# A change to a kernel

A Trainium2 kernel in Tile for eight cores. Each change is traced through the code before it is run; then its result is given, and at the end why.

## The inputs

From the reference program:

~~~python
kernel_name = 'mk_audio_tower_d1_tok_audfeat1024_r4_93ba7c'
~~~

The reference program's inputs, by name, type and shape, before any split over the cores:

~~~text
x: bfloat16 [32, 375, 256]
L0_tok_conv_w: bfloat16 [256, 256, 2]
L0_tok_conv_b: bfloat16 [256]
L0_tok_ln_gamma: bfloat16 [256]
L0_tok_ln_beta: bfloat16 [256]
L0_attn_W_q: bfloat16 [256, 256]
L0_attn_W_k: bfloat16 [256, 256]
L0_attn_W_v: bfloat16 [256, 256]
L0_attn_W_o: bfloat16 [256, 256]
L0_attn_W_down_kv: bfloat16 [256, 64]
L0_attn_W_up_k: bfloat16 [64, 256]
L0_attn_W_up_v: bfloat16 [64, 256]
L0_ffn_gate_w: bfloat16 [16, 256]
L0_ffn_Wg: bfloat16 [16, 1024, 256]
L0_ffn_Wu: bfloat16 [16, 1024, 256]
L0_ffn_Wd: bfloat16 [16, 256, 1024]
L0_ffn_Sg: bfloat16 [512, 256]
L0_ffn_Su: bfloat16 [512, 256]
L0_ffn_Sd: bfloat16 [256, 512]
~~~

## The kernel

This version passes the check below. Parts that the changes do not touch are left out, as marked.

~~~python
from concourse import mybir
import concourse.bass as bass
from concourse.masks import make_identity
from concourse.kernels.custom_comms.mesh import tile_mesh_einops_device
BF = mybir.dt.bfloat16
F16 = mybir.dt.float16
F32 = mybir.dt.float32
I32 = mybir.dt.int32
AF = mybir.ActivationFunctionType
AL = mybir.AluOpType
AX = mybir.AxisListType
SH = ("core_a", "core_b", "hbm")
G8 = [list(range(8))]
NB, T, D = 4, 188, 256
N = NB * T
CAP = 752
TS = [128] * 5 + [112]
EPS = 1e-5
ROW = 288
ITERS = 11
def input_shard_spec():
    return {
        "x": (SH, None, None),
        "L0_ffn_Wg": (SH, None, None),
        "L0_ffn_Wu": (SH, None, None),
        "L0_ffn_Wd": (SH, None, None),
    }
def kernel(tc, ins, outs):
# ... lines 29 to 31 left out
    PE, V, S, P = nc.tensor, nc.vector, nc.scalar, nc.gpsimd
    x = ins["x"]
    table = nc.dram_tensor("tok_table", [8 * 768, ROW // 2], I32)
    dense = nc.dram_tensor("dense_eo", [8 * 768, D], BF)
    fin = nc.dram_tensor("fin_all", [8 * 768, D], BF)
    with tc.sbuf_pool(name="cst", bufs=1) as cst, tc.sbuf_pool(name="wts", bufs=1) as wts:
        S.preload_act_table_set("natural_log_exp_and_others")
        identf = cst.tile([128, 128], F32, name="identf")
        make_identity(nc, identf[:])
        ident = cst.tile([128, 128], BF, name="ident")
        V.tensor_copy(ident[:], identf[:])
        halfI = cst.tile([128, 128], BF, name="halfI")
        V.tensor_scalar(halfI[:], identf[:], 0.5, None, AL.mult)
        ones1 = cst.tile([1, 128], BF, name="ones1")
        V.memset(ones1[:], 1.0)
        epsT = cst.tile([128, 1], F32, name="epsT")
        V.memset(epsT[:], EPS)
        def load_nat(name, src, a, w, eng):
            t = wts.tile([128, a, w], BF, name=name)
            eng.dma_start(out=t[:], in_=src.rearrange("(a p) w -> p a w", p=128))
            return t
        h2 = cst.tile([128, 6, D], F32, name="h2")
        xtab_i = cst.tile([128, 6, ROW // 2], I32, name="xtab")
        P.memset(xtab_i[:, 5, :], 0)
        xtab = xtab_i[:].bitcast(BF)
        xnT = cst.tile([128, 2, 768], BF, name="xnT")
        h2T = cst.tile([128, 2, 768], F32, name="h2T")
        rs2 = cst.tile([128, 6], F32, name="rs2")
        gwT = cst.tile([128, 2, 16], F32, name="gwT")
        scw = cst.tile([128, 94], F32, name="scw")
        bones = cst.tile([128, 128], BF, name="bones")
        tri = cst.tile([128, 128], BF, name="tri")
# ... lines 64 to 66 left out
        P.affine_select(out=tri[:], in_=bones[:], pattern=[[1, 128]], compare_op=AL.is_gt, fill=0.0, base=0, channel_multiplier=-1)
        iot = cst.tile([128, 768], F16, name="iot")
        P.iota(iot[:], pattern=[[1, 768]], base=0, channel_multiplier=0, allow_small_or_imprecise_dtypes=True)
        sval = cst.tile([128, 6], F32, name="sval")
        P.iota(sval[:], pattern=[[128, 6]], base=0, channel_multiplier=1, allow_small_or_imprecise_dtypes=True)
        ones94 = cst.tile([128, 94], BF, name="ones94")
        P.memset(ones94[:], 1.0)
        kv = cst.tile([128, 3], F32, name="kv")
        P.iota(kv[:], pattern=[[1, 3]], base=1, channel_multiplier=0, allow_small_or_imprecise_dtypes=True)
        rc_i = cst.tile([128, 3], I32, name="rc_i")
# ... lines 77 to 79 left out
        with tc.sbuf_pool(name="pa", bufs=1) as pa, tc.sbuf_pool(name="pw", bufs=3) as pw, \
                tc.psum_pool(name="psA", bufs=1) as ps:
            def sm_():
                return ps.tile([128, 512], F32, name="s", bufs=4)
            def mm():
                return ps.tile([128, 512], F32, name="m", bufs=3)
            def mb():
                return ps.tile([128, 1024], BF, name="m", bufs=3)
            def om():
                return ps.tile([128, 512], F32, name="o", bufs=1)
            cw = pa.tile([128, 2, 512], BF, name="cw")
            nc.sync.dma_start(out=cw[:], in_=ins["L0_tok_conv_w"].rearrange("(a p) i k -> p a (i k)", p=128))
            vec3 = pa.tile([1, 3, 256], BF, name="vec3")
            for i, nme in enumerate(("L0_tok_conv_b", "L0_tok_ln_gamma", "L0_tok_ln_beta")):
                P.dma_start(out=vec3[:, i, :], in_=ins[nme].rearrange("(p f) -> p f", p=1))
            xt = pa.tile([128, 6, 512], BF, name="xt")
# ... lines 96 to 121 left out
            wup = wts.tile([64, 2, 256], BF, name="wup")
# ... lines 123 to 126 left out
            gw = wts.tile([16, 256], BF, name="gw")
# ... lines 128 to 136 left out
            wc = pa.tile([128, 4, 256], BF, name="wc")
# ... lines 138 to 148 left out
            gb = pa.tile([128, 512], F32, name="gb")
# ... lines 150 to 152 left out
            xT = pa.tile([128, 6, 4, 128], BF, name="xT")
            for t in range(6):
                n = TS[t]
                pt = ps.tile([128, 1024], BF, name="s", bufs=4)
# ... lines 157 to 163 left out
            wkv = pa.tile([128, 2, 256], BF, name="wkv")
            P.tensor_tensor(wkv[:], wk[:], wv[:], AL.add)
            wkvT = pa.tile([128, 2, 256], BF, name="wkvT")
# ... lines 167 to 172 left out
            wlT = pa.tile([64, 256], BF, name="wlT")
# ... lines 174 to 177 left out
            wqp = pa.tile([128, 2, 4, 4, 32], BF, name="wqp")
            wkp = pa.tile([128, 2, 4, 4, 32], BF, name="wkp")
            P.memset(wqp[:], 0.0)
            P.memset(wkp[:], 0.0)
            wvp = pa.tile([128, 2, 256], BF, name="wvp")
# ... lines 183 to 189 left out
            gwf = pa.tile([16, 256], F32, name="gwf")
            gsum = pa.tile([16, 1], F32, name="gsum")
            V.tensor_scalar(gwf[:], gw[:], 1.0, None, AL.mult, AL.add, accum_out=gsum[:])
            gm = pa.tile([16, 1], F32, name="gm")
# ... lines 194 to 199 left out
            dec = pa.tile([128, 2, T], F32, name="dec")
# ... lines 201 to 208 left out
            onesk = pa.tile([128, 2], F32, name="onesk")
# ... lines 210 to 214 left out
            zT = pa.tile([128, 2, NB, 192], BF, name="zT")
            P.memset(zT[:, :, :, 188:192], 0.0)
            VA = []
            for b in range(NB):
                va = pa.tile([128, 16, 17], BF, name=f"va{b}")
                vb = pa.tile([128, 8, 2, 17], BF, name=f"vb{b}")
                P.memset(va[:, :, 16:17], 1.0)
                P.memset(vb[:], 0.0)
                for hf in range(2):
                    r = slice(64 * hf, 64 * hf + 64)
                    P.tensor_copy(vb[r, :, hf, 16:17], onesk[r, 1:2].unsqueeze(1).broadcast_to([64, 8, 1]))
                VA.append((va, vb))
            rcall = pa.tile([128, NB, 2, 2, 8], F32, name="rcall")
            P.memset(rcall[:], 1.0)
            lgp = pa.tile([128, 6, 16], F32, name="lgp")
            P.memset(lgp[:, 5, :], 0.0)
            fac = pa.tile([128, 192], BF, name="fac")
            facf = pa.tile([128, 192], F32, name="facf")
            P.iota(facf[:], pattern=[[1, 192]], base=-128, channel_multiplier=0, allow_small_or_imprecise_dtypes=True)
            S.activation(facf[:], facf[:], AF.Abs)
            S.activation(fac[:], facf[:], AF.Exp, scale=-0.01)
            h = pa.tile([128, 6, D], F32, name="h")
            z = pa.tile([128, 6, D], BF, name="z")
            def stats(src, n, rs):
                st = pw.tile([128, 6], F32, name="st", bufs=6)
                ag = pw.tile([128, 2], F32, name="ag", bufs=6)
                lv = pw.tile([128, 1], F32, name="lv", bufs=6)
                V.bn_stats(st[0:n], src)
                V.bn_aggr(ag[0:n], st[0:n])
                S.activation(lv[0:n], ag[0:n, 1:2], AF.Ln, bias=epsT[0:n])
                S.activation(rs, lv[0:n], AF.Exp, scale=-0.5)
                return ag
            rsT = pa.tile([128, 2, 6], F32, name="rsT")
            def tok_conv(t, pc):
                n = TS[t]
                PE.matmul(pc[0:n, 0:256], lhsT=ones1[:, 0:n], rhs=vec3[:, 0, :], start=True, stop=False, skip_group_check=True)
                for kt in range(4):
                    ih = kt % 2
                    PE.matmul(pc[0:n, 0:256], lhsT=xT[:, t, kt, 0:n], rhs=wc[:, kt, :], start=False, stop=False, skip_group_check=True)
                    PE.matmul(pc[0:n, ih * 128:ih * 128 + 128], lhsT=xT[:, t, kt, 0:n], rhs=halfI[:], start=False, stop=(kt == 3), skip_group_check=True)
            def tok_z(t):
                n = TS[t]
                pz = mb()
                for i in range(2):
                    PE.transpose(pz[:, i * 128:i * 128 + n], z[0:n, t, i * 128:i * 128 + 128], ident[0:n, 0:n])
                g = t * 128
                while g < t * 128 + n:
                    b = g // T
                    e = min(t * 128 + n, (b + 1) * T)
                    S.copy(zT[:, :, b, g - b * T:e - b * T],
                           pz[:, 0:256].rearrange("p (i c) -> p i c", i=2)[:, :, g - t * 128:e - t * 128])
                    g = e
            def tok(*grp):
                pcs, ags = {}, {}
                for t in grp:
                    pcs[t] = sm_()[:, 0:256]
                    tok_conv(t, pcs[t])
                for t in grp:
                    ags[t] = stats(pcs[t][0:TS[t]], TS[t], rsT[0:TS[t], 0, t:t + 1])
                for t in grp:
                    n = TS[t]
                    V.scalar_tensor_tensor(h[0:n, t, :], pcs[t][0:n], ags[t][0:n, 0:1], gb[0:n, 0:256], AL.subtract, AL.mult)
                for t in grp:
                    n = TS[t]
                    V.scalar_tensor_tensor(h[0:n, t, :], h[0:n, t, :], rsT[0:n, 0, t:t + 1], gb[0:n, 256:512], AL.mult, AL.add)
                for t in grp:
                    ags[t] = stats(h[0:TS[t], t, :], TS[t], rsT[0:TS[t], 1, t:t + 1])
                for t in grp:
                    n = TS[t]
                    V.tensor_scalar(z[0:n, t, :], h[0:n, t, :], ags[t][0:n, 0:1], rsT[0:n, 1, t:t + 1], AL.subtract, AL.mult)
                for t in grp:
                    tok_z(t)
            zero = cst.tile([128, 1536], BF, name="zero")
            P.tensor_scalar(zero[:], xT[:, 0:3, :, :].rearrange("p a b c -> p (a b c)"), 0.0, None, AL.mult)
            for i in range(8):
                nc.sync.dma_start(
                    out=dense[i * 768:(i + 1) * 768, :].rearrange("(p a) d -> p (a d)", p=128),
                    in_=zero[:],
                )
            oT = pa.tile([128, 2, N], BF, name="oT")
            QT, KT, Q2, K2 = [], [], [], []
            def qkv(b):
                qt = pa.tile([128, 4, T], BF, name=f"qt{b}")
                kt_ = pa.tile([128, 4, 192], BF, name=f"kt{b}")
                q2 = pa.tile([128, 4, T], BF, name=f"q2{b}")
                k2 = pa.tile([128, 4, 192], BF, name=f"k2{b}")
                va, vb = VA[b]
                QT.append(qt)
                KT.append(kt_)
                Q2.append(q2)
                K2.append(k2)
                for gp in range(2):
                    gs = slice(gp * 2, gp * 2 + 2)
                    pq, pk = mm(), mm()
                    for gi in range(2):
                        g = gp * 2 + gi
                        for i in range(2):
                            PE.matmul(pq[:, gi * T:(gi + 1) * T], lhsT=wqp[:, i, g, :, :].rearrange("p j d -> p (j d)"), rhs=zT[:, i, b, 0:T], start=(i == 0), stop=(i == 1))
                    for gi in range(2):
                        g = gp * 2 + gi
                        for i in range(2):
                            PE.matmul(pk[:, gi * 192:(gi + 1) * 192], lhsT=wkp[:, i, g, :, :].rearrange("p j d -> p (j d)"), rhs=zT[:, i, b, :], start=(i == 0), stop=(i == 1))
                    S.copy(qt[:, gs, :].rearrange("p a b -> p (a b)"), pq[:, 0:2 * T])
                    V.tensor_copy(kt_[:, gs, :].rearrange("p a b -> p (a b)"), pk[:, 0:384])
                    P.tensor_tensor(q2[:, gs, :], qt[:, gs, :], fac[:, 0:T].unsqueeze(1).broadcast_to([128, 2, T]), AL.mult)
                    P.tensor_tensor(k2[:, gs, :], kt_[:, gs, :], fac[:].unsqueeze(1).broadcast_to([128, 2, 192]), AL.mult)
                pv = mm()
                for i in range(2):
                    PE.matmul(pv[:, 0:256], lhsT=zT[:, i, b, 0:128], rhs=wvp[:, i, :], start=(i == 0), stop=(i == 1))
                for hf in range(2):
                    for i in range(2):
                        PE.matmul(pv[64 * hf:64 * hf + 64, 256:512], lhsT=zT[:, i, b, 128:192], rhs=wvp[:, i, :], start=(i == 0), stop=(i == 1), skip_group_check=True)
                S.copy(va[:, :, 0:16], pv[:, 0:256].rearrange("p (h d) -> p h d", h=16))
                for hf in range(2):
                    r = slice(64 * hf, 64 * hf + 64)
                    (V.tensor_copy if hf else S.copy)(vb[r, :, hf, 0:16], pv[r, 256:512].rearrange("p (m f d) -> p m f d", m=8, f=2)[:, :, hf, :])
            def scores(b, hh):
                qt, kt_, q2, k2 = QT[b], KT[b], Q2[b], K2[b]
                Pt = []
                for u in range(3):
                    su_ = [sm_(), sm_()]
                    for gi in range(2):
                        g = hh * 2 + gi
                        c = gi * T
                        if u < 2:
                            for (kk, qq, q0, q1) in ((kt_, qt, 0, 128), (k2, q2, 128, T)):
                                for bank in range(2):
                                    r = slice(32 * (u * 2 + bank), 32 * (u * 2 + bank) + 16)
                                    PE.matmul(su_[bank][:, c + q0:c + q1], lhsT=kk[r, g, 0:128], rhs=qq[r, g, q0:q1], start=True, stop=True, skip_group_check=True)
                        else:
                            for (kk, qq, q0, q1) in ((k2, q2, 0, 128), (kt_, qt, 128, T)):
                                for bank in range(2):
                                    for hf in range(2):
                                        r = slice(32 * (bank * 2 + hf), 32 * (bank * 2 + hf) + 16)
                                        PE.matmul(su_[bank][64 * hf:64 * hf + 64, c + q0:c + q1], lhsT=kk[r, g, 128:192], rhs=qq[r, g, q0:q1], start=True, stop=True, skip_group_check=True)
                    q0, q1 = (0, 128) if u < 2 else (128, T)
                    pe_ = pw.tile([128, 4, T], BF, name=f"pp{u}")
                    for bank in range(2):
                        sv = su_[bank][:, 0:2 * T].rearrange("p (b q) -> p b q", b=2)[:, :, q0:q1]
                        V.tensor_tensor(sv, sv, dec[:, u // 2, q0:q1].unsqueeze(1).broadcast_to([128, 2, q1 - q0]), AL.mult)
                        S.activation(pe_[:, 2 * bank:2 * bank + 2, :].rearrange("p a q -> p (a q)"), su_[bank][:, 0:2 * T], AF.Exp, scale=1.0 / 16)
                    Pt.append(pe_)
                return Pt
            def pv_out(b, hh, Pt):
                va, vb = VA[b]
                o = om()
                for gi in range(2):
                    g = hh * 2 + gi
                    for m in range(2):
                        for (qi, q0, q1) in ((0, 0, 128), (1, 128, T)):
                            n = q1 - q0
                            c0 = qi * 136 + (gi * 4 + 2 * m) * 17
                            PE.matmul(o[0:n, c0:c0 + 34], lhsT=Pt[2][:, m * 2 + gi, q0:q1], rhs=vb[:, g * 2 + m, :, :].rearrange("p f d -> p (f d)"), start=True, stop=False, skip_group_check=True)
                            for f in range(2):
                                PE.matmul(o[0:n, c0 + 17 * f:c0 + 17 * f + 17], lhsT=Pt[m][:, f * 2 + gi, q0:q1], rhs=va[:, g * 4 + 2 * m + f, :], start=False, stop=True, skip_group_check=True)
                on = pw.tile([128, 2, 128], BF, name="on")
                pt = mb()
                for (qi, n) in ((0, 128), (1, 60)):
                    ov = o[0:n, qi * 136:qi * 136 + 136].rearrange("p (h d) -> p h d", d=17)
                    rc = rcall[0:n, b, hh, qi, :]
                    V.reciprocal(rc, ov[:, :, 16])
                    V.tensor_tensor(on[0:n, qi, :].rearrange("p (h d) -> p h d", d=16), ov[:, :, 0:16],
                                    rc.unsqueeze(2).broadcast_to([n, 8, 16]), AL.mult)
                    PE.transpose(pt[:, qi * 128:qi * 128 + n], on[0:n, qi, :], ident[0:n, 0:n])
                S.copy(oT[:, hh, b * T:(b + 1) * T], pt[:, 0:T])
            agp = {}
            def post_a(t):
                n = TS[t]
                pw_ = mm()
                for i in range(2):
                    PE.matmul(pw_[0:n, 0:256], lhsT=oT[:, i, t * 128:t * 128 + n], rhs=wo[:, i, :], start=(i == 0), stop=(i == 1))
                V.tensor_tensor(h2[0:n, t, :], pw_[0:n, 0:256], h[0:n, t, :], AL.add)
                agp[t] = stats(h2[0:n, t, :], n, rs2[0:n, t:t + 1])
            def post_b(t):
                n = TS[t]
                ph = mm()
                for i in range(2):
                    PE.transpose(ph[:, i * 128:i * 128 + n], h2[0:n, t, i * 128:i * 128 + 128], identf[0:n, 0:n])
                S.copy(h2T[:, :, t * 128:t * 128 + n], ph[:, 0:256].rearrange("p (i c) -> p i c", i=2)[:, :, 0:n])
                for i in range(2):
                    PE.matmul(ph[0:n, 256:272], lhsT=h2T[:, i, t * 128:t * 128 + n], rhs=gwT[:, i, :], start=(i == 0), stop=(i == 1))
                V.tensor_scalar(lgp[0:n, t, :], ph[0:n, 256:272], rs2[0:n, t:t + 1], None, AL.mult)
                V.tensor_scalar(xtab[0:n, t, 0:256], h2[0:n, t, :], agp[t][0:n, 0:1], rs2[0:n, t:t + 1], AL.subtract, AL.mult)
            def post_c(t):
                n = TS[t]
                pt = mb()
                for i in range(2):
                    PE.transpose(pt[:, i * 128:i * 128 + n], xtab[0:n, t, i * 128:i * 128 + 128], ident[0:n, 0:n])
                S.copy(xnT[:, :, t * 128:t * 128 + n], pt[:, 0:256].rearrange("p (i c) -> p i c", i=2)[:, :, 0:n])
            mx = pa.tile([128, 6], F32, name="mx")
            sm = pa.tile([128, 6], F32, name="sm")
            wt = pa.tile([128, 6, 16], F32, name="wt")
            wtT = pa.tile([16, N], F32, name="wtT")
            def gate(t0, t1):
                nt = t1 - t0
                V.tensor_reduce(mx[:, t0:t1], lgp[:, t0:t1, :], AX.X, AL.max)
                V.tensor_tensor(wt[:, t0:t1, :], lgp[:, t0:t1, :], mx[:, t0:t1].unsqueeze(2).broadcast_to([128, nt, 16]), AL.subtract)
                S.activation(wt[:, t0:t1, :], wt[:, t0:t1, :], AF.Exp)
                V.tensor_reduce(sm[:, t0:t1], wt[:, t0:t1, :], AX.X, AL.add)
                V.reciprocal(sm[:, t0:t1], sm[:, t0:t1])
                V.tensor_tensor(wt[:, t0:t1, :], wt[:, t0:t1, :], sm[:, t0:t1].unsqueeze(2).broadcast_to([128, nt, 16]), AL.mult)
                pt = mm()
                w = 0
                for t in range(t0, t1):
                    n = TS[t]
                    PE.transpose(pt[0:16, w:w + n], wt[0:n, t, :], identf[0:n, 0:n])
                    w += n
                S.copy(wtT[:, t0 * 128:t0 * 128 + w], pt[0:16, 0:w])
                P.tensor_copy(xtab[:, t0:t1, 256:288].bitcast(F32), wt[:, t0:t1, :])
            def post(tiles):
                for t in tiles:
                    post_a(t)
                for t in tiles:
                    post_b(t)
            tok(0, 1)
            qkv(0)
            Pt = scores(0, 0)
            tok(2)
            pv_out(0, 0, Pt)
            Pt = scores(0, 1)
            qkv(1)
            pv_out(0, 1, Pt)
            Pt = scores(1, 0)
            tok(3, 4)
            post((0,))
            pv_out(1, 0, Pt)
            Pt = scores(1, 1)
            qkv(2)
            pv_out(1, 1, Pt)
            Pt = scores(2, 0)
            tok(5)
            post((1,))
            pv_out(2, 0, Pt)
            Pt = scores(2, 1)
            qkv(3)
            pv_out(2, 1, Pt)
            Pt = scores(3, 0)
            post((2, 3))
            pv_out(3, 0, Pt)
            Pt = scores(3, 1)
            gate(0, 4)
            for t in range(4):
                post_c(t)
            pv_out(3, 1, Pt)
            post((4, 5))
            gate(4, 6)
            bad = pa.tile([128, 2], BF, name="bad")
            scrf = pa.tile([128, 2, 128], BF, name="scrf")
            rcf = rcall[:].rearrange("p b x q h -> p (b x q h)")
            V.tensor_scalar(scrf[:, 0, :], rcf, 1e-25, None, AL.is_ge, AL.add, accum_out=bad[:, 0:1])
            V.tensor_scalar(scrf[:, 1, :], rcf, 1e25, None, AL.is_le, AL.add, accum_out=bad[:, 1:2])
            onec = pa.tile([128, 1], BF, name="onec")
            P.memset(onec[:], 1.0)
            pf = mm()
            PE.matmul(pf[0:1, 0:2], lhsT=onec[:], rhs=bad[:], start=True, stop=True)
            fl = pa.tile([1, 4], F32, name="fl")
            V.tensor_scalar(fl[:, 0:2], pf[0:1, 0:2], 128 * 128 - 0.5, None, AL.is_ge, AL.add, accum_out=fl[:, 2:3])
            fli = pa.tile([1, 1], I32, name="fli")
            V.tensor_copy(fli[:], fl[:, 2:3])
            ok = nc.values_load(fli[0:1, 0:1], engines=(mybir.EngineType.Pool, mybir.EngineType.Activation, mybir.EngineType.PE, mybir.EngineType.DVE))
            with tc.If(ok < 2):
                with tc.sbuf_pool(name="px", bufs=1) as px:
                    for b in range(NB):
                        va, vb = VA[b]
                        for (qi, q0, n) in ((0, 0, 128), (1, 128, 60)):
                            sx = px.tile([128, 16, T], F32, name="sx")
                            for hp in range(8):
                                p1 = mm()
                                for k in range(2):
                                    hd = hp * 2 + k
                                    g, jj = hd // 4, hd % 4
                                    r = slice(32 * jj, 32 * jj + 16)
                                    PE.matmul(p1[0:n, k * T:(k + 1) * T], lhsT=QT[b][r, g, q0:q0 + n], rhs=KT[b][r, g, 0:T], start=True, stop=True, skip_group_check=True)
                                V.tensor_tensor(sx[0:n, hp * 2:hp * 2 + 2, :], p1[0:n, 0:2 * T].rearrange("p (a k) -> p a k", a=2),
                                                dec[0:n, qi, :].unsqueeze(1).broadcast_to([n, 2, T]), AL.mult)
                            xm = px.tile([128, 3, 16], F32, name="xm")
                            V.tensor_reduce(xm[0:n, 0, :], sx[0:n], AX.X, AL.max)
                            V.tensor_tensor(sx[0:n], sx[0:n], xm[0:n, 0, :].unsqueeze(2).broadcast_to([n, 16, T]), AL.subtract)
                            xp = px.tile([128, 16, T], BF, name="xp")
                            S.activation(xp[0:n], sx[0:n], AF.Exp, scale=1.0 / 16)
                            V.tensor_reduce(xm[0:n, 1, :], xp[0:n], AX.X, AL.add)
                            V.reciprocal(xm[0:n, 2, :], xm[0:n, 1, :])
                            pT = px.tile([128, 16, 128], BF, name="pT")
                            pB = px.tile([128, 8, 128], BF, name="pB")
                            for q in range(2):
                                p2 = mb()
                                for k in range(8):
                                    PE.transpose(p2[:, k * 128:k * 128 + n], xp[0:n, q * 8 + k, 0:128], ident[0:n, 0:n])
                                S.copy(pT[:, q * 8:q * 8 + 8, 0:n], p2[:].rearrange("p (k c) -> p k c", k=8)[:, :, 0:n])
                            p3 = mb()
                            for f in range(2):
                                for m in range(8):
                                    PE.transpose(p3[64 * f:64 * f + 60, m * 128:m * 128 + n], xp[0:n, m * 2 + f, 128:T], ident[0:n, 0:n])
                            for f in range(2):
                                S.copy(pB[64 * f:64 * f + 60, :, 0:n], p3[64 * f:64 * f + 60, :].rearrange("p (k c) -> p k c", k=8)[:, :, 0:n])
                            p4 = mm()
                            for hd in range(16):
                                m, f = hd // 2, hd % 2
                                PE.matmul(p4[0:n, hd * 16:hd * 16 + 16], lhsT=pT[:, hd, 0:n], rhs=va[:, hd, 0:16], start=True, stop=False, skip_group_check=True)
                                PE.matmul(p4[0:n, hd * 16:hd * 16 + 16], lhsT=pB[64 * f:64 * f + 60, m, 0:n], rhs=vb[64 * f:64 * f + 60, m, f, 0:16], start=False, stop=True, skip_group_check=True)
                            xo = px.tile([128, 256], BF, name="xo")
                            V.tensor_tensor(xo[0:n].rearrange("p (h d) -> p h d", d=16), p4[0:n, 0:256].rearrange("p (h d) -> p h d", d=16),
                                            xm[0:n, 2, :].unsqueeze(2).broadcast_to([n, 16, 16]), AL.mult)
                            p5 = mb()
                            for i in range(2):
                                PE.transpose(p5[:, i * 128:i * 128 + n], xo[0:n, i * 128:i * 128 + 128], ident[0:n, 0:n])
                            S.copy(oT[:, :, b * T + q0:b * T + q0 + n], p5[:, 0:256].rearrange("p (i q) -> p i q", i=2)[:, :, 0:n])
                    for t in range(6):
                        post((t,))
                        if t < 4:
                            post_c(t)
                    gate(0, 3)
                    gate(3, 6)
            tile_mesh_einops_device(
                tc, scw[:], wtT[:],
                rearrange="R (S e) (c t) -> S (e R c) t", sizes=dict(e=2, c=8),
                replica_groups=G8, strict_dest=True, stream="a",
            )
            for t in (4, 5):
                post_c(t)
            tile_mesh_einops_device(
                tc, table[:, :].rearrange("(r t p) f -> r t p f", r=8, t=6), xtab_i[:],
                repeat="R p t f -> S R t p f", replica_groups=G8, stream="b",
            )
        with tc.sbuf_pool(name="pb", bufs=1) as pb, tc.sbuf_pool(name="pq", bufs=3) as pq, \
                tc.psum_pool(name="psB", bufs=1, reuse_waits="tile") as ps:
            def mm():
                return ps.tile([128, 512], F32, name="m", bufs=8)
            def mb():
                return ps.tile([128, 1024], BF, name="m", bufs=8)
            evac = [0]
            def tr(name, src, ka, kb):
                dst = pb.tile([128, kb, ka * 128], BF, name=name)
                per = 8 // ka if ka <= 8 else 1
                for b0 in range(0, kb, per):
                    nb = min(per, kb - b0)
                    pt = mb()
                    for bb in range(nb):
                        for a in range(ka):
                            PE.transpose(pt[:, (bb * ka + a) * 128:(bb * ka + a + 1) * 128], src[:, a, (b0 + bb) * 128:(b0 + bb + 1) * 128], ident[:])
                    S.copy(dst[:, b0:b0 + nb, :].rearrange("p a b -> p (a b)"), pt[:, 0:nb * ka * 128])
                return dst
            sgT = tr("sgT", sg, 4, 2)
            suT = tr("suT", su, 4, 2)
            sdT = tr("sdT", sd, 2, 4)
            def glu(name, gT, uT, xTr, ni):
                hT = pb.tile([128, ni, CAP], BF, name=name)
                for i in range(ni):
                    for c in range(2):
                        pg, pu = mm(), mm()
                        for (pp, ww) in ((pg, gT), (pu, uT)):
                            for k in range(2):
                                PE.matmul(pp[:, 0:376], lhsT=ww[:, k, i * 128:i * 128 + 128], rhs=xTr[:, k, c * 376:c * 376 + 376], start=(k == 0), stop=(k == 1))
                        gg = pq.tile([128, 376], BF, name="gg")
                        S.activation(gg[:], pg[:, 0:376], AF.Gelu)
                        V.tensor_tensor(hT[:, i, c * 376:c * 376 + 376], pu[:, 0:376], gg[:], AL.mult)
                return hT
            hS = glu("hS", sgT, suT, xnT, 4)
            for t in range(6):
                n = TS[t]
                pd = mm()
                for i in range(4):
                    PE.matmul(pd[0:n, 0:256], lhsT=hS[:, i, t * 128:t * 128 + n], rhs=sdT[:, i, :], start=(i == 0), stop=(i == 3))
                V.tensor_tensor(h2[0:n, t, :], pd[0:n, 0:256], h2[0:n, t, :], AL.add)
            wT = []
            for e in range(2):
                wT.append((tr(f"wgT{e}", wge[e], 8, 2), tr(f"wuT{e}", wue[e], 8, 2), tr(f"wdT{e}", wde[e], 2, 8)))
            lo = pb.tile([128, 1], F32, name="lo")
            cand = pb.tile([128, 3], F32, name="cand")
            V.memset(lo[:], 0.0)
            V.tensor_scalar(cand[:], kv[:], 0.25, None, AL.mult)
            for it in range(ITERS):
                step = 0.25 ** (it + 1)
                cnt = pq.tile([128, 3], BF, name="cnt")
                for k in range(3):
                    scr = pq.tile([128, 94], BF, name="scr")
# ... lines 591 to 593 left out
                base = pq.tile([128, 3], F32, name="base")
                V.tensor_scalar(base[:], kv[:], step * 0.25, lo[:], AL.mult, AL.add)
                nn = pq.tile([128, 1], F32, name="nn")
                sc3 = pq.tile([128, 3], F32, name="sc3")
                V.tensor_scalar(sc3[:], pc[:, 0:3], CAP - 0.5, None, AL.is_ge, AL.add, accum_out=nn[:])
                if it + 1 < ITERS:
                    ncand = pq.tile([128, 3], F32, name="cand2")
                    V.scalar_tensor_tensor(ncand[:], nn[:].broadcast_to([128, 3]), step, base[:], AL.mult, AL.add)
                    cand = ncand
                nlo = pq.tile([128, 1], F32, name="lo2")
                V.scalar_tensor_tensor(nlo[:], nn[:], step, lo[:], AL.mult, AL.add)
                lo = nlo
            cum = pb.tile([128, 94], F32, name="cum")
            cumt = pb.tile([128, 94], F32, name="cumt")
            gt = pb.tile([128, 94], BF, name="gt")
            ge = pb.tile([128, 94], BF, name="ge")
            sel = pb.tile([128, 94], BF, name="sel")
            tt = pb.tile([128, 94], BF, name="tt")
            cgt = pb.tile([128, 2], BF, name="cgt")
            hi = pb.tile([128, 1], F32, name="hi")
# ... lines 614 to 622 left out
            quota = pb.tile([128, 1], F32, name="quota")
# ... lines 624 to 627 left out
            cntb = pb.tile([128, 1], BF, name="cntb")
# ... lines 629 to 631 left out
            off = pb.tile([128, 1], F32, name="off")
            V.tensor_copy(off[:], po[:, 0:1])
            Gx = pb.tile([128, 96], F16, name="Gx")
            V.tensor_scalar(Gx[:, 0:94], cum[:], off[:], None, AL.add)
            V.tensor_copy(Gx[:, 94:96], rc_i[:, 1:3])
            end = pb.tile([128, 1], F32, name="end")
            V.tensor_scalar(end[:], cum[:, 93:94], off[:], None, AL.add)
            A1 = pb.tile([128, 768], F16, name="A1")
            V.tensor_scalar(A1[:], iot[:], off[:], None, AL.is_ge)
            A = pb.tile([128, 768], F16, name="A")
            V.scalar_tensor_tensor(A[:], iot[:], end[:], A1[:], AL.is_lt, AL.mult)
            idx = pb.tile([128, 12], I32, name="idx")
            for e in range(2):
                jj = pb.tile([128, 6], F32, name=f"jj{e}")
                rcb = pb.tile([128, 6, 2], F32, name=f"rcb{e}")
                for hf in range(2):
# ... lines 648 to 652 left out
                    cmp = pq.tile([128, 3, 94], BF, name="cmp")
# ... lines 654 to 658 left out
            xg_i = pb.tile([128, 12, ROW // 2], I32, name="xg")
# ... lines 660 to 670 left out
            wsl = pb.tile([128, 12], F32, name="wsl")
            eo = pb.tile([128, 12, D], BF, name="eo")
            for e in range(2):
                gT, uT, dT = wT[e]
                xgT = pb.tile([128, 2, 768], BF, name=f"xgT{e}")
# ... lines 676 to 703 left out
            recvs = [pb.tile([128, 8, 3, D], BF, name=f"recv{c}") for c in range(2)]
            evs = [pb.tile([128, 8, 3, D], BF, name=f"ev{c}") for c in range(2)]
            ress = [pb.tile([128, 3, D], BF, name=f"res{c}") for c in range(2)]
            P.memset(ress[1][:, 2, :], 0.0)
            dv = dense[:, :].rearrange("(s t p) d -> s t p d", s=8, t=6)
            for c in range(2):
                with tc.collective(replica_groups=G8, shared_outs=[recvs[c][:]], sems=1, stream=f"a{c}") as cc:
# ... lines 711 to 713 left out
                    for si in scat:
                        tc.add_manual_dep(snd, si.ins.name, mybir.DependencyInfo(mybir.DependencyClass.Sync, mybir.DependencyReason.DATA), reason="scattered rows")
# ... lines 716 to 735 left out
~~~

## The check

Each version is built for the chip and then run in the instruction-level simulator with its race detector on. The run must end, and the outputs must be finite and agree with the reference within bounds. A version can fail by a data race, a semaphore race, a deadlock, NaN or inf, wrong values, a read of memory that it has not written, or a refusal by the build. The simulator fills memory that was never written with NaN and refuses most reads of bytes that still belong to an earlier tile. Tile gives a tile its slot at its first write; tiles of one tag take their slots in the order in which the code first writes them, while other ready work may be reordered; a deadlock over slots is found when the kernel is built.

## Change 1, to the kernel above

~~~diff
--- before.py
+++ after.py
@@ -282,8 +282,6 @@
                 for t in grp:
                     n = TS[t]
                     V.tensor_scalar(z[0:n, t, :], h[0:n, t, :], ags[t][0:n, 0:1], rsT[0:n, 1, t:t + 1], AL.subtract, AL.mult)
-                for t in grp:
-                    tok_z(t)
             zero = cst.tile([128, 1536], BF, name="zero")
             P.tensor_scalar(zero[:], xT[:, 0:3, :, :].rearrange("p a b c -> p (a b c)"), 0.0, None, AL.mult)
             for i in range(8):
@@ -293,31 +291,28 @@
                 )
             oT = pa.tile([128, 2, N], BF, name="oT")
             QT, KT, Q2, K2 = [], [], [], []
-            def qkv(b):
-                qt = pa.tile([128, 4, T], BF, name=f"qt{b}")
-                kt_ = pa.tile([128, 4, 192], BF, name=f"kt{b}")
-                q2 = pa.tile([128, 4, T], BF, name=f"q2{b}")
-                k2 = pa.tile([128, 4, 192], BF, name=f"k2{b}")
+            for b in range(NB):
+                QT.append(pa.tile([128, 4, T], BF, name=f"qt{b}"))
+                KT.append(pa.tile([128, 4, 192], BF, name=f"kt{b}"))
+                Q2.append(pa.tile([128, 4, T], BF, name=f"q2{b}"))
+                K2.append(pa.tile([128, 4, 192], BF, name=f"k2{b}"))
+            def qk(b, gp):
+                gs = slice(gp * 2, gp * 2 + 2)
+                pq, pk = mm(), mm()
+                for gi in range(2):
+                    g = gp * 2 + gi
+                    for i in range(2):
+                        PE.matmul(pq[:, gi * T:(gi + 1) * T], lhsT=wqp[:, i, g, :, :].rearrange("p j d -> p (j d)"), rhs=zT[:, i, b, 0:T], start=(i == 0), stop=(i == 1))
+                S.copy(QT[b][:, gs, :].rearrange("p a b -> p (a b)"), pq[:, 0:2 * T])
+                for gi in range(2):
+                    g = gp * 2 + gi
+                    for i in range(2):
+                        PE.matmul(pk[:, gi * 192:(gi + 1) * 192], lhsT=wkp[:, i, g, :, :].rearrange("p j d -> p (j d)"), rhs=zT[:, i, b, :], start=(i == 0), stop=(i == 1))
+                V.tensor_copy(KT[b][:, gs, :].rearrange("p a b -> p (a b)"), pk[:, 0:384])
+                P.tensor_tensor(Q2[b][:, gs, :], QT[b][:, gs, :], fac[:, 0:T].unsqueeze(1).broadcast_to([128, 2, T]), AL.mult)
+                P.tensor_tensor(K2[b][:, gs, :], KT[b][:, gs, :], fac[:].unsqueeze(1).broadcast_to([128, 2, 192]), AL.mult)
+            def vproj(b):
                 va, vb = VA[b]
-                QT.append(qt)
-                KT.append(kt_)
-                Q2.append(q2)
-                K2.append(k2)
-                for gp in range(2):
-                    gs = slice(gp * 2, gp * 2 + 2)
-                    pq, pk = mm(), mm()
-                    for gi in range(2):
-                        g = gp * 2 + gi
-                        for i in range(2):
-                            PE.matmul(pq[:, gi * T:(gi + 1) * T], lhsT=wqp[:, i, g, :, :].rearrange("p j d -> p (j d)"), rhs=zT[:, i, b, 0:T], start=(i == 0), stop=(i == 1))
-                    for gi in range(2):
-                        g = gp * 2 + gi
-                        for i in range(2):
-                            PE.matmul(pk[:, gi * 192:(gi + 1) * 192], lhsT=wkp[:, i, g, :, :].rearrange("p j d -> p (j d)"), rhs=zT[:, i, b, :], start=(i == 0), stop=(i == 1))
-                    S.copy(qt[:, gs, :].rearrange("p a b -> p (a b)"), pq[:, 0:2 * T])
-                    V.tensor_copy(kt_[:, gs, :].rearrange("p a b -> p (a b)"), pk[:, 0:384])
-                    P.tensor_tensor(q2[:, gs, :], qt[:, gs, :], fac[:, 0:T].unsqueeze(1).broadcast_to([128, 2, T]), AL.mult)
-                    P.tensor_tensor(k2[:, gs, :], kt_[:, gs, :], fac[:].unsqueeze(1).broadcast_to([128, 2, 192]), AL.mult)
                 pv = mm()
                 for i in range(2):
                     PE.matmul(pv[:, 0:256], lhsT=zT[:, i, b, 0:128], rhs=wvp[:, i, :], start=(i == 0), stop=(i == 1))
@@ -328,53 +323,51 @@
                 for hf in range(2):
                     r = slice(64 * hf, 64 * hf + 64)
                     (V.tensor_copy if hf else S.copy)(vb[r, :, hf, 0:16], pv[r, 256:512].rearrange("p (m f d) -> p m f d", m=8, f=2)[:, :, hf, :])
-            def scores(b, hh):
+            def score(b, hh, u):
                 qt, kt_, q2, k2 = QT[b], KT[b], Q2[b], K2[b]
-                Pt = []
-                for u in range(3):
-                    su_ = [sm_(), sm_()]
+                su_ = [sm_(), sm_()]
+                near = [(kt_, qt, 0, 128), (k2, q2, 128, T)] if u < 2 else [(kt_, qt, 128, T), (k2, q2, 0, 128)]
+                for (kk, qq, q0, q1) in near:
                     for gi in range(2):
                         g = hh * 2 + gi
                         c = gi * T
-                        if u < 2:
-                            for (kk, qq, q0, q1) in ((kt_, qt, 0, 128), (k2, q2, 128, T)):
-                                for bank in range(2):
-                                    r = slice(32 * (u * 2 + bank), 32 * (u * 2 + bank) + 16)
-                                    PE.matmul(su_[bank][:, c + q0:c + q1], lhsT=kk[r, g, 0:128], rhs=qq[r, g, q0:q1], start=True, stop=True, skip_group_check=True)
-                        else:
-                            for (kk, qq, q0, q1) in ((k2, q2, 0, 128), (kt_, qt, 128, T)):
-                                for bank in range(2):
-                                    for hf in range(2):
-                                        r = slice(32 * (bank * 2 + hf), 32 * (bank * 2 + hf) + 16)
-                                        PE.matmul(su_[bank][64 * hf:64 * hf + 64, c + q0:c + q1], lhsT=kk[r, g, 128:192], rhs=qq[r, g, q0:q1], start=True, stop=True, skip_group_check=True)
-                    q0, q1 = (0, 128) if u < 2 else (128, T)
-                    pe_ = pw.tile([128, 4, T], BF, name=f"pp{u}")
-                    for bank in range(2):
-                        sv = su_[bank][:, 0:2 * T].rearrange("p (b q) -> p b q", b=2)[:, :, q0:q1]
-                        V.tensor_tensor(sv, sv, dec[:, u // 2, q0:q1].unsqueeze(1).broadcast_to([128, 2, q1 - q0]), AL.mult)
-                        S.activation(pe_[:, 2 * bank:2 * bank + 2, :].rearrange("p a q -> p (a q)"), su_[bank][:, 0:2 * T], AF.Exp, scale=1.0 / 16)
-                    Pt.append(pe_)
-                return Pt
-            def pv_out(b, hh, Pt):
+                        for bank in range(2):
+                            if u < 2:
+                                r = slice(32 * (u * 2 + bank), 32 * (u * 2 + bank) + 16)
+                                PE.matmul(su_[bank][:, c + q0:c + q1], lhsT=kk[r, g, 0:128], rhs=qq[r, g, q0:q1], start=True, stop=True, skip_group_check=True)
+                            else:
+                                for hf in range(2):
+                                    r = slice(32 * (bank * 2 + hf), 32 * (bank * 2 + hf) + 16)
+                                    PE.matmul(su_[bank][64 * hf:64 * hf + 64, c + q0:c + q1], lhsT=kk[r, g, 128:192], rhs=qq[r, g, q0:q1], start=True, stop=True, skip_group_check=True)
+                q0, q1 = (0, 128) if u < 2 else (128, T)
+                pe_ = pw.tile([128, 4, T], BF, name=f"pp{u}")
+                for bank in range(2):
+                    sv = su_[bank][:, 0:2 * T].rearrange("p (b q) -> p b q", b=2)[:, :, q0:q1]
+                    V.tensor_tensor(sv, sv, dec[:, u // 2, q0:q1].unsqueeze(1).broadcast_to([128, 2, q1 - q0]), AL.mult)
+                    S.activation(pe_[:, 2 * bank:2 * bank + 2, :].rearrange("p a q -> p (a q)"), su_[bank][:, 0:2 * T], AF.Exp, scale=1.0 / 16)
+                return pe_
+            def pv_mm(b, hh, Pt, o, gi):
                 va, vb = VA[b]
-                o = om()
-                for gi in range(2):
-                    g = hh * 2 + gi
-                    for m in range(2):
-                        for (qi, q0, q1) in ((0, 0, 128), (1, 128, T)):
-                            n = q1 - q0
-                            c0 = qi * 136 + (gi * 4 + 2 * m) * 17
-                            PE.matmul(o[0:n, c0:c0 + 34], lhsT=Pt[2][:, m * 2 + gi, q0:q1], rhs=vb[:, g * 2 + m, :, :].rearrange("p f d -> p (f d)"), start=True, stop=False, skip_group_check=True)
-                            for f in range(2):
-                                PE.matmul(o[0:n, c0 + 17 * f:c0 + 17 * f + 17], lhsT=Pt[m][:, f * 2 + gi, q0:q1], rhs=va[:, g * 4 + 2 * m + f, :], start=False, stop=True, skip_group_check=True)
+                g = hh * 2 + gi
+                for m in range(2):
+                    for (qi, q0, q1) in ((0, 0, 128), (1, 128, T)):
+                        n = q1 - q0
+                        c0 = qi * 136 + (gi * 4 + 2 * m) * 17
+                        PE.matmul(o[0:n, c0:c0 + 34], lhsT=Pt[2][:, m * 2 + gi, q0:q1], rhs=vb[:, g * 2 + m, :, :].rearrange("p f d -> p (f d)"), start=True, stop=False, skip_group_check=True)
+                        for f in range(2):
+                            PE.matmul(o[0:n, c0 + 17 * f:c0 + 17 * f + 17], lhsT=Pt[m][:, f * 2 + gi, q0:q1], rhs=va[:, g * 4 + 2 * m + f, :], start=False, stop=True, skip_group_check=True)
+            def pv_norm(b, hh, o):
                 on = pw.tile([128, 2, 128], BF, name="on")
+                for (qi, n) in ((0, 128), (1, 60)):
+                    V.reciprocal(rcall[0:n, b, hh, qi, :], o[0:n, qi * 136:qi * 136 + 136].rearrange("p (h d) -> p h d", d=17)[:, :, 16])
+                for (qi, n) in ((0, 128), (1, 60)):
+                    ov = o[0:n, qi * 136:qi * 136 + 136].rearrange("p (h d) -> p h d", d=17)
+                    V.tensor_tensor(on[0:n, qi, :].rearrange("p (h d) -> p h d", d=16), ov[:, :, 0:16],
+                                    rcall[0:n, b, hh, qi, :].unsqueeze(2).broadcast_to([n, 8, 16]), AL.mult)
+                return on
+            def pv_tr(b, hh, on):
                 pt = mb()
                 for (qi, n) in ((0, 128), (1, 60)):
-                    ov = o[0:n, qi * 136:qi * 136 + 136].rearrange("p (h d) -> p h d", d=17)
-                    rc = rcall[0:n, b, hh, qi, :]
-                    V.reciprocal(rc, ov[:, :, 16])
-                    V.tensor_tensor(on[0:n, qi, :].rearrange("p (h d) -> p h d", d=16), ov[:, :, 0:16],
-                                    rc.unsqueeze(2).broadcast_to([n, 8, 16]), AL.mult)
                     PE.transpose(pt[:, qi * 128:qi * 128 + n], on[0:n, qi, :], ident[0:n, 0:n])
                 S.copy(oT[:, hh, b * T:(b + 1) * T], pt[:, 0:T])
             agp = {}
@@ -421,43 +414,62 @@
                     w += n
                 S.copy(wtT[:, t0 * 128:t0 * 128 + w], pt[0:16, 0:w])
                 P.tensor_copy(xtab[:, t0:t1, 256:288].bitcast(F32), wt[:, t0:t1, :])
-            def post(tiles):
-                for t in tiles:
-                    post_a(t)
-                for t in tiles:
-                    post_b(t)
             tok(0, 1)
-            qkv(0)
-            Pt = scores(0, 0)
             tok(2)
-            pv_out(0, 0, Pt)
-            Pt = scores(0, 1)
-            qkv(1)
-            pv_out(0, 1, Pt)
-            Pt = scores(1, 0)
-            tok(3, 4)
-            post((0,))
-            pv_out(1, 0, Pt)
-            Pt = scores(1, 1)
-            qkv(2)
-            pv_out(1, 1, Pt)
-            Pt = scores(2, 0)
-            tok(5)
-            post((1,))
-            pv_out(2, 0, Pt)
-            Pt = scores(2, 1)
-            qkv(3)
-            pv_out(2, 1, Pt)
-            Pt = scores(3, 0)
-            post((2, 3))
-            pv_out(3, 0, Pt)
-            Pt = scores(3, 1)
-            gate(0, 4)
-            for t in range(4):
-                post_c(t)
-            pv_out(3, 1, Pt)
-            post((4, 5))
-            gate(4, 6)
+            tok_z(0)
+            tok_z(1)
+            qk(0, 0)
+            tok_z(2)
+            qk(0, 1)
+            vproj(0)
+            def L(f, *a):
+                return lambda: f(*a)
+            fill = {
+                (0, 0): [[L(tok, 3)], [L(qk, 1, 0)], []],
+                (0, 1): [[L(tok_z, 3), L(tok, 4)], [L(qk, 1, 1)], [L(vproj, 1)]],
+                (1, 0): [[L(tok_z, 4), L(tok, 5)], [L(post_a, 0)], []],
+                (1, 1): [[L(qk, 2, 0)], [L(tok_z, 5), L(post_b, 0)], []],
+                (2, 0): [[L(qk, 2, 1)], [L(vproj, 2)], [L(post_a, 1)]],
+                (2, 1): [[L(qk, 3, 0)], [L(post_b, 1)], [L(post_c, 0)]],
+                (3, 0): [[L(qk, 3, 1)], [L(vproj, 3)], [L(post_c, 1)]],
+                (3, 1): [[L(post_a, 2)], [L(post_a, 3)], [L(post_b, 2), L(post_b, 3)]],
+            }
+            with tc.manual_schedule(engines={mybir.EngineType.PE}):
+                prev = None
+                for b in range(NB):
+                    for hh in range(2):
+                        f = fill[(b, hh)]
+                        Pt = [score(b, hh, 0)]
+                        if prev:
+                            o = om()
+                            pv_mm(*prev, o, 0)
+                        for x_ in f[0]:
+                            x_()
+                        Pt.append(score(b, hh, 1))
+                        if prev:
+                            pv_mm(*prev, o, 1)
+                            on = pv_norm(prev[0], prev[1], o)
+                        for x_ in f[1]:
+                            x_()
+                        Pt.append(score(b, hh, 2))
+                        if prev:
+                            pv_tr(prev[0], prev[1], on)
+                        for x_ in f[2]:
+                            x_()
+                        prev = (b, hh, Pt)
+                o = om()
+                pv_mm(*prev, o, 0)
+                pv_mm(*prev, o, 1)
+                on = pv_norm(prev[0], prev[1], o)
+                gate(0, 4)
+                post_c(2)
+                post_c(3)
+                pv_tr(prev[0], prev[1], on)
+                post_a(4)
+                post_a(5)
+                post_b(4)
+                post_b(5)
+                gate(4, 6)
             bad = pa.tile([128, 2], BF, name="bad")
             scrf = pa.tile([128, 2, 128], BF, name="scrf")
             rcf = rcall[:].rearrange("p b x q h -> p (b x q h)")
@@ -520,7 +532,8 @@
                                 PE.transpose(p5[:, i * 128:i * 128 + n], xo[0:n, i * 128:i * 128 + 128], ident[0:n, 0:n])
                             S.copy(oT[:, :, b * T + q0:b * T + q0 + n], p5[:, 0:256].rearrange("p (i q) -> p i q", i=2)[:, :, 0:n])
                     for t in range(6):
-                        post((t,))
+                        post_a(t)
+                        post_b(t)
                         if t < 4:
                             post_c(t)
                     gate(0, 3)
~~~

### Trace

1. The hunks, in order.
- `tok` no longer calls `tok_z`. Callers must write `zT` (pool `pa`) through psum tag "m".
- `qkv(b)` becomes `qk(b, gp)` and `vproj(b)`. `QT/KT/Q2/K2` are allocated up front, and tag "m" is taken twice per `qk` and once per `vproj`.
- `scores` becomes `score(b, hh, u)`, two tiles of tag "s" each, with the matmul order changed; `pp{u}` is unchanged.
- `pv_out` becomes `pv_mm` (tag "o", one buffer), `pv_norm` (`rcall`, `on`) and `pv_tr` (tag "m", writes `oT`).
- `post` goes. The driver becomes a `fill` table run inside `tc.manual_schedule` over PE.
- The fallback calls `post_a(t)` and `post_b(t)` directly.

2. Does each `tok_z` precede the `qk` that reads its columns? Batch b holds tokens 188b to 188b+187. Batch 0 needs tiles 0 and 1; batch 1 needs 1 and 2; batch 2 needs 2 to 4; batch 3 needs 4 and 5. `tok_z(0)` and `tok_z(1)` come before `qk(0, 0)`. `tok_z(2)` comes before the loop, and `qk(1, 0)` is in round (0,0). `tok_z(3)` is in (0,1) and `tok_z(4)` in (1,0), while `qk(2, 0)` is in (1,1). `tok_z(5)` is in (1,1) and `qk(3, 0)` in (2,1). Each `tok_z(t)` also follows its `tok(t)`: `tok(3)` is in (0,0), `tok(4)` in (0,1), `tok(5)` in (1,0). Columns 188:192 come from `P.memset(zT[:, :, :, 188:192], 0.0)`. No gap here.

3. Does `score(b, hh, u)` find its q and k? It reads `g = hh * 2 + gi`, so hh=0 needs `qk(b, 0)` and hh=1 needs `qk(b, 1)`. For b=1 these are in (0,0) and (0,1). For b=2, `qk(2, 0)` is in (1,1), and `qk(2, 1)` is f[0] of (2,0), before round (2,1). For b=3 they are in (2,1) and (3,0). All are written before use.

4. Does `pv_mm` find `va` and `vb`? Batch 1 is first used in round (1,1), with `vproj(1)` in (0,1). Batch 2 is first used in (2,1), with `vproj(2)` in (2,0). Batch 3 is first used in (3,1), with `vproj(3)` in (3,0). Satisfied.

5. The score banks: each matmul has `start=True, stop=True` on its own columns and partitions. The Trainium skill's PSUM page says such a start clears the written bits, not the data, so regrouping the order loses nothing when no later matmul accumulates there. The near and far column ranges, 0:128 and 128:188, still fill 0:376 for both values of gi before the DVE multiply and the Exp.

6. Could in-order PE deadlock over slots? Tag "o" has one buffer. Round (0,1) opens the first `o`, and `pv_norm` reads it on DVE in the same round, before the next round's `pv_mm(*prev, o, 0)`. Tag "s" has four: `score` takes two, and `tok` takes one between scores. Their readers are DVE and ACT work needing only earlier PE writes. Tag "m" has three: `qk` takes two, freed by `S.copy` and `V.tensor_copy`, and the others take one each. `post_b` waits for `h2T` from its own transpose, which is earlier. `pp{u}` has three slots and holds two at a time. `ag` has six: `agp[0]` lives from its `post_a` to `post_b(0)` with no long run of stats between. No cycle appears.

7. Does `post_a(t)` find `oT`? It reads both halves: `for i in range(2): PE.matmul(pw_[0:n, 0:256], lhsT=oT[:, i, t * 128:t * 128 + n], ...)`. Half i is written by `pv_tr(b, i, on)` through `S.copy(oT[:, hh, b * T:(b + 1) * T], pt[:, 0:T])`. A round goes: score 0, `pv_mm` 0, f[0], score 1, `pv_mm` 1, `pv_norm`, f[1], score 2, `pv_tr(prev)`, f[2].

8. By hand. Round (0,0): prev is None, nothing written to `oT`. Round (0,1): prev is (0,0), so `pv_tr(0, 0, on)` writes `oT[:, 0, 0:188]`. Round (1,0): prev is (0,1), and its `pv_tr` would write `oT[:, 1, 0:188]` after score 2. But `fill[(1, 0)]` is `[[L(tok_z, 4), L(tok, 5)], [L(post_a, 0)], []]`, so `post_a(0)` is f[1] and comes before that `pv_tr`. At i=1 it reads `oT[:, 1, 0:128]`.

9. Has anything else written those bytes? `oT = pa.tile([128, 2, N], BF, name="oT")` is followed by no memset. Its printed writers are `pv_tr` and the fallback, which is later in the code. No omitted range lies between its allocation and this point. The tile already has its slot from `pv_tr(0, 0)`, so it is not a read of a tile without a place. Dependencies follow the traced program order, so the later copy becomes a write after this read and waits for it. PE order is fixed by the schedule too. No schedule repairs it.

10. Consequence: the 128 by 128 block is never-written SBUF, filled with NaN by the simulator. The matmul puts NaN in `pw_`, then in `h2[0:128, 0, :]`, and the row statistics, gate and output follow. The fallback would not mend it: `rcall` comes from `o`, which is sound, so `ok` stays 2.

11. The other `post_a` places. `post_a(1)`, tokens 128 to 255, needs batches 0 and 1; it is f[2] of (2,0), after `pv_tr(1, 1)` in that round. `post_a(2)`, tokens 256 to 383, needs batches 1 and 2; it is in (3,1), with `pv_tr(2, 1)` in (3,0). `post_a(3)` needs batch 2 only. `post_a(4)` and `post_a(5)` follow the last `pv_tr`. Only tile 0 is early. `post_c(0)` and `post_c(1)` follow their `post_b`, and `gate(0, 4)` follows `post_b(3)`.

12. Weighing: the one fault is certain on every schedule: `post_a(0)` reads `oT[:, 1, 0:128]` before any write. No race arises, since the later write is ordered behind the read, and no cycle was found. The first thing met should be the read of unwritten memory, with NaN as what it carries onward. Forecast: failure by that read.

Verdict before the run: it reads memory that it has not written, or goes out of bounds (chance of passing: 3 in 100).

### Result

The version read memory that it had not written, or went out of bounds.

~~~text
concourse.bass_interp.WorkerFailure: Worker process crashed during simulation: 1 (exit code 1), 2 (exit code 1), 3 (exit code 1), 4 (exit code 1), 5 (exit code 1), 6 (exit code 1), 7 (exit code 1), 8 (exit code 1)
Worker 1 raised RuntimeError: Attempt to read data for sbuf tensor oT_358 (id: 75) accessed memory that's uninitialized
(The other workers' errors are in this exception's `raised`, and on stderr.)
~~~

## Trying a fix

Steps 8 and 9 found this: `oT_358` in the message is `oT`, whose block `oT[:, 1, 0:128]` `post_a(0)` reads before `pv_tr(0, 1, on)`. Worker 1's error names it; all eight workers crashed. Moving `post_a(0)` to f[2] of round (1,0) supplies the missing write.

~~~diff
--- before.py
+++ after.py
@@ -428,5 +428,5 @@
                 (0, 0): [[L(tok, 3)], [L(qk, 1, 0)], []],
                 (0, 1): [[L(tok_z, 3), L(tok, 4)], [L(qk, 1, 1)], [L(vproj, 1)]],
-                (1, 0): [[L(tok_z, 4), L(tok, 5)], [L(post_a, 0)], []],
+                (1, 0): [[L(tok_z, 4), L(tok, 5)], [], [L(post_a, 0)]],
                 (1, 1): [[L(qk, 2, 0)], [L(tok_z, 5), L(post_b, 0)], []],
                 (2, 0): [[L(qk, 2, 1)], [L(vproj, 2)], [L(post_a, 1)]],
~~~

In round (1,0), f[2] runs after `pv_tr(0, 1, on)`, so both halves of columns 0:128 are written. `post_b(0)` still follows in (1,1), with no other stats between them. The "m" tile of `pv_tr` is freed by a copy that needs only earlier work, so three buffers suffice. The other `post_a` places hold. The remaining risk is a later fault that this early crash hid, in the reordered PE stream or the collectives. Chance of passing: 90 in 100.

The patched version passed the check.

The run confirms that the patched order passes the check, with no second fault behind the crash; it does not show what a chip does, as the patched version was not run on one. The patch cures the fault and keeps the split and the PE schedule. It gives up the place of `post_a(0)` between scores 1 and 2 of round (1,0). By the code, round (1,1) `f[0]` would also do, since it comes after `pv_tr(0, 1, on)` and before `post_b(0)`.

## Why change 1 failed

Tile orders a read behind the writes already traced, so a writer traced later can only wait for the reader: the order of the calls in the Python code decides which bytes `post_a(0)` gets. `oT` has no memset to fall back on. Before the change `pv_out(0, 1, Pt)` stood ahead of `post((0,))`, which protected the read. A chip would be harmed too: the matmul would use whatever bytes lie there and give wrong `h2` for tile 0 (not run).

The trace in hindsight. Steps 7 to 9 decided it, and they hold. The recount of step 11 agrees: batches start at tokens 0, 188, 376 and 564; `post_a(1)` in (2, 0) `f[2]` follows `pv_tr(1, 1, on)`, and `post_a(2)` in (3, 1) follows `pv_tr(2, 1, on)`. The patched version moves `post_a(0)` alone and passes.

The NaN chain and the fallback of step 10 are not run, because the read itself was refused.

No deciding step rested on left-out lines. The first result settles that the build met no slot deadlock before simulation, as step 6 expected, and the passing run shows the same for the patched version.

To carry over. When a function is split and its pieces are interleaved through a schedule table, walk the table by round and check each reader against the last writer of every slice it reads, here both halves of `oT`, allowing for the pieces that belong to the previous round.
